# A change to a kernel

A Trainium2 kernel in raw Bass. Each change is traced through the code before it is run; then its result is given, and at the end why.

## The inputs

From the reference program:

~~~python
kernel_name = 'mk_xattn_ffn_d1_seqx_r4_0d354f'
~~~

The reference program's inputs, by name, type and shape:

~~~text
x: float32 [4, 512, 256]
ctx_1024: float32 [4, 512, 256]
mask_Bx1x1xS2_ff0: float32 [4, 1, 1, 512]
L0_xattn_W_Q: float32 [16, 256, 64]
L0_xattn_W_K: float32 [16, 256, 64]
L0_xattn_W_V: float32 [16, 256, 64]
L0_xattn_W_O: float32 [16, 64, 256]
L0_xattn_b_Q: float32 [16, 64]
L0_xattn_b_K: float32 [16, 64]
L0_xattn_b_V: float32 [16, 64]
L0_xattn_b_O: float32 [256]
L0_ffn_shared_w1: float32 [512, 256]
L0_ffn_shared_w2: float32 [256, 512]
L0_ffn_expert_w1: float32 [8, 512, 256]
L0_ffn_expert_w2: float32 [8, 256, 512]
L0_ffn_router_w: float32 [8, 256]
L0_ffn_ln_gamma: float32 [256]
L0_ffn_ln_beta: float32 [256]
~~~

## The kernel

This version passes the check below. Parts that the changes do not touch are left out, as marked.

~~~python
from contextlib import ExitStack
import concourse.bass as bass
from concourse import mybir
F32 = mybir.dt.float32
F32R = mybir.dt.float32r
ALU = mybir.AluOpType
ACT = mybir.ActivationFunctionType
AX = mybir.AxisListType
P = 128
B, S, D = 4, 512, 256
T = B * S
NT = T // P
KT = D // P
H, DH = 16, 64
HP = H // 2
QT = S // P
# ... lines 17 to 21 left out
SCALE = float(DH) ** -0.5
W8 = 1.0 / SCALE
FAR = -1e30
S_OFF = [P * i * (i + 1) // 2 for i in range(QT)]
S_W = [P * (i + 1) for i in range(QT)]
S_ALL = P * QT * (QT + 1) // 2
T_UNITS = [[0], [1, 3], [2]]
T_W = [S - P * j for j in range(QT)]
T_OFF = {0: 0, 1: T_W[0], 3: T_W[0] + T_W[1], 2: T_W[0] + T_W[1] + T_W[3]}
# ... lines 31 to 37 stand in the diff
            return ctx.enter_context(nc.sbuf_tensor(name, shape, dt))
        def sem(name):
            return ctx.enter_context(nc.semaphore(name))
        xh, xl = sb("xh", [P, KT, T], F32R), sb("xl", [P, KT, T], F32R)
        ch, cl = sb("ch", [P, KT, T], F32R), sb("cl", [P, KT, T], F32R)
        xin = sb("xin", [P, 2, QT, D])
        cin = sb("cin", [P, 2, KT, S])
        ident = sb("ident", [P, P])
        maskb = sb("maskb", [P, S])
        seen = sb("seen", [P, P])
        ignore = sb("ignore", [P, P])
        madd = sb("madd", [P, B, S_ALL])
        stats = sb("stats", [P, QT, 6])
        mv = sb("mv", [P, QT, 2])
        var_eps = sb("var_eps", [P, QT])
        neg_half = sb("neg_half", [P, QT])
# ... lines 54 to 60 stand in the diff
        NSB = 4
        sc = sb("sc", [P, NSB, S_ALL])
        mx = sb("mx", [P, NSB, QT])
        nm = sb("nm", [P, NSB, QT])
        rs = sb("rs", [P, NSB, QT])
        rc = sb("rc", [P, NSB, QT])
        ph, pl = sb("ph", [P, 2, S_ALL], F32R), sb("pl", [P, 2, S_ALL], F32R)
        zz = sb("zz", [P, 2, S])
        sps = ctx.enter_context(nc.psum_tensor("sps", [P, 3, 512], F32))
        tps = ctx.enter_context(nc.psum_tensor("tps", [P, 2, 512], F32))
        zps = ctx.enter_context(nc.psum_tensor("zps", [P, 512], F32))
        pps = ctx.enter_context(nc.psum_tensor("pps", [P, 2, 512], F32))
        SB_ = [(0, 0), (0, P), (1, 0), (2, 0)]
# ... lines 74 to 103 stand in the diff
                    sp.wait_ge(s_xt, b - 1)
# ... lines 105 to 129 stand in the diff
            pool.wait_ge(s_gp, 3)
            pool.affine_select(out=seen[:], in_=seen[:], compare_op=ALU.is_ge, fill=0.0, base=0,
                               pattern=[[-1, P]], channel_multiplier=1).then_inc(s_gp, 1)
            pool.affine_select(out=ignore[:], in_=ignore[:], compare_op=ALU.is_ge, fill=W8 * IGNORE, base=0,
                               pattern=[[-1, P]], channel_multiplier=1).then_inc(s_gp, 1)
            for b in range(B):
                k = b % 2
                pool.wait_ge(s_ve, b + 1)
                pool.tensor_tensor(rstd[:], var_eps[:], neg_half[:], ALU.pow).then_inc(s_rstd, 1)
# ... lines 139 to 146 stand in the diff
                pool.wait_ge(s_gp, 5 + 8 * b + 4)
                for i in range(QT):
                    dg = madd[:, b, S_OFF[i] + P * i:S_OFF[i] + P * (i + 1)]
# ... lines 150 to 172 stand in the diff
                    pe.wait_ge(s_xl, b)
                for kt in range(KT):
                    for t in range(QT):
                        last = pe.transpose(pps[:, kt, t * P:(t + 1) * P], xin[:, b % 2, t, kt * P:(kt + 1) * P], ident[:])
                last.then_inc(s_xt, 1)
# ... lines 178 to 262 stand in the diff
                cols = slice(b * S, (b + 1) * S)
                act.wait_ge(s_cin[b % 2], 16 * (b // 2 + 1))
# ... lines 265 to 323 stand in the diff
                for k in range(2):
                    dve.memset(buf[DH:P, k, 0, :].bitcast(F32), 0.0).then_inc(s_zero, 1)
                    dve.memset(buf[0:DH, k, 1, :].bitcast(F32), 0.0).then_inc(s_zero, 1)
            for b in range(B):
# ... lines 328 to 334 left out
                dve.tensor_scalar(var_eps[:], mv[:, :, 1], EPS, None, ALU.add).then_inc(s_ve, 1)
                dve.wait_ge(s_rstd, b + 1)
                for t in range(QT):
                    dve.tensor_scalar(xin[:, b % 2, t, :], xin[:, b % 2, t, :], mv[:, t, 0:1], rstd[:, t:t + 1],
                                      ALU.subtract, ALU.mult).then_inc(s_xn, 1)
                dve.wait_ge(s_xh, b + 1)
# ... lines 341 to 420 stand in the diff
        ht = ctx.enter_context(nc.sbuf_tensor("ht", [P, KT, T], F32))
        gate = ctx.enter_context(nc.sbuf_tensor("gate", [P, B, QT, NE + 1], F32))
        router(nc, ap, zt, x2, ht, gate)
        expert_loop(nc, ap, x2, ht, gate, out)
def router(nc, ap, zt, x2, ht, gate):
    ctx = ExitStack()
    with ctx:
        def sb(name, shape, dt=F32):
            return ctx.enter_context(nc.sbuf_tensor(name, shape, dt))
        def sem(name):
            return ctx.enter_context(nc.semaphore(name))
        ident = sb("ident2", [P, P])
# ... lines 433 to 438 stand in the diff
        hs = sb("hs", [P, KT, S])
        stats = sb("stats2", [P, QT, 6])
        mv = sb("mv2", [P, QT, 2])
# ... lines 442 to 447 left out
        ops = ctx.enter_context(nc.psum_tensor("ops", [P, 2, 512], F32))
        hps = ctx.enter_context(nc.psum_tensor("hps", [P, 2, 512], F32))
        rps = ctx.enter_context(nc.psum_tensor("rps", [P, QT, NE], F32))
        r_in, r_gp, r_x = sem("r_in"), sem("r_gp"), sem("r_x")
# ... lines 452 to 457 stand in the diff
             r_log: 1, r_e: 1, r_ez: 1, r_res: 4, r_h: 1}
        def at(turn, s, k):
            return turn * C[s] + (C[s] + k)
# ... lines 461 to 467 stand in the diff
                sp.dma_start(xg[:], ap["x"].rearrange("(b t p) d -> b p t d", b=B, p=P)[b]).then_inc(r_x, 16)
                zv = zt.rearrange("h p (b t q) -> b t p h q", b=B, q=P)
                for t in range(QT):
                    sp.wait_ge(r_o, at(b, r_o, max(t - 1, 0)))
                    sp.dma_start(zs[:, t % 2], zv[b, t]).then_inc(r_z[t % 2], 16)
        @block.gpsimd
        def _(pool):
            for s, c in C.items():
                pool.sem_inc(s, c)
# ... lines 477 to 479 left out
            for b in range(B):
                pool.memset(gate[:, b, :, 0:1], 1.0).then_inc(r_gp, 1)
            with pool.Fori(0, B) as b:
                for k in range(2):
                    pool.wait_ge(r_ve, at(b, r_ve, k + 1))
# ... lines 485 to 494 stand in the diff
                    last.then_inc(r_o, 1)
                pe.wait_ge(r_h, at(b, r_h, 1))
                pe.wait_ge(r_hc, at(b, r_hc, 0))
                for kt in range(KT):
                    for t in range(QT):
                        last = pe.transpose(hps[:, kt, t * P:(t + 1) * P], hg[:, t, kt * P:(kt + 1) * P], ident[:])
                last.then_inc(r_ht, 1)
                pe.wait_ge(r_hc, at(b, r_hc, 1))
                pe.wait_ge(r_ez, at(b, r_ez, 0))
                for t in range(QT):
                    for kt in range(KT):
                        last = pe.matmul(rps[:, t, :], hs[:, kt, t * P:(t + 1) * P], wr[:, kt, :], start=(kt == 0), stop=(kt == 1))
                last.then_inc(r_log, 1)
        @block.scalar
        def _(act):
            with act.Fori(0, B) as b:
                act.wait_ge(r_ht, at(b, r_ht, 1))
                act.wait_ge(r_log, at(b, r_log, 0))
                act.activation(hs[:], hps[:], ACT.Copy).then_inc(r_hc, 1)
                act.wait_ge(r_hc, at(b, r_hc, 1))
                act.activation(ht[:].rearrange("p k (b n) -> p k b n", b=B)[:, :, b, :], hs[:], ACT.Copy).then_inc(r_hd, 1)
                act.wait_ge(r_e, at(b, r_e, 1))
# ... lines 517 to 524 stand in the diff
                    count[0] += 1
                    ins.then_inc(r_dve, 1)
                    dve.wait_ge(r_dve, at(b, r_dve, count[0]))
                def row(k):
                    return rows[:, k:k + 1, :].to_broadcast([P, QT, D])
                def norm(src, dst, k):
                    for t in range(QT):
                        link(dve.bn_stats(stats[:, t, :], src[:, t, :]))
                    dve.sem_inc(r_passed, 1)
                    for t in range(QT):
                        link(dve.bn_aggr(mv[:, t, :], stats[:, t, :]))
                        dve.sem_inc(r_passed, 1)
                    dve.tensor_scalar(ve[:], mv[:, :, 1], EPS, None, ALU.add).then_inc(r_ve, 1)
                    dve.wait_ge(r_pow, at(b, r_pow, k + 1))
                    for t in range(QT):
                        link(dve.tensor_scalar(dst[:, t, :], src[:, t, :], mv[:, t, 0:1], rstd[:, t:t + 1],
                                               ALU.subtract, ALU.mult))
# ... lines 542 to 553 left out
                mx, em, es, ix, pr = (tiny[:, n] for n in range(5))
# ... lines 555 to 572 left out
def expert_loop(nc, ap, x2, ht, gate, out):
    ctx = ExitStack()
    with ctx:
        def sb(name, shape, dt=F32):
            return ctx.enter_context(nc.sbuf_tensor(name, shape, dt))
        def sem(name):
            return ctx.enter_context(nc.semaphore(name))
# ... lines 580 to 588 left out
        sps = ctx.enter_context(nc.psum_tensor("sps3", [P, 2, 512], F32))
        fps = ctx.enter_context(nc.psum_tensor("fps", [P, 4, 512], F32))
        yps = ctx.enter_context(nc.psum_tensor("yps", [P, 2, 512], F32))
# ... lines 592 to 594 left out
        C = {e_w: 32, e_dve: 9, e_abs: 2, e_sum: 1, e_t: 1, e_f: 16, e_g: 16, e_y: 16, e_ym: 16, e_acc: 16}
        def at(turn, s, k):
            return turn * C[s] + (C[s] + k)
# ... lines 598 to 613 left out
        def _(pe):
            pe.wait_ge(e_one, 1)
            with pe.Fori(0, NE + 1) as e:
# ... lines 617 to 627 left out
                for c in range(B):
                    for j in range(FT):
                        pe.wait_ge(e_g, at(e, e_g, max(4 * c + j - 3, 0)))
                        for kt in range(KT):
                            last = pe.matmul(fps[:, j, :], t1[:, kt, j * P:(j + 1) * P], ht[:, kt, c * S:(c + 1) * S],
# ... lines 633 to 635 left out
                    for t in range(QT):
                        n = 4 * c + t
                        pe.wait_ge(e_ym, at(e, e_ym, max(n - 1, 0)))
                        for j in range(FT):
                            last = pe.matmul(yps[:, n % 2, 0:D], g[:, c % 2, j, t * P:(t + 1) * P], t2[:, j, :],
# ... lines 641 to 651 left out
        def _(dve):
            with dve.Fori(0, NE + 1) as e:
# ... lines 654 to 673 left out
                link(dve.scalar_tensor_tensor(out=a2[:], in0=w2[:], scalar=-1.0, in1=hb2, op0=ALU.mult, op1=ALU.is_gt))
                dve.tensor_tensor(t2[:], t2[:], a2[:], ALU.subtract).then_inc(e_t, 1)
                for n in range(NT):
# ... lines 677 to 680 left out
                    dve.scalar_tensor_tensor(out=y[:, n % 2, :], in0=yps[:, n % 2, 0:D], scalar=gate[:, c, t, bass.ds(e, 1)],
                                             in1=s2b[:], op0=ALU.mult, op1=ALU.mult).then_inc(e_ym, 1)
                    dve.wait_ge(e_ym, at(e, e_ym, n + 1))
                    dve.tensor_tensor(x2[:, c, t, :], x2[:, c, t, :], y[:, n % 2, :], ALU.add).then_inc(e_acc, 1)
def kernel(**inputs):
    import numpy as _np
    import concourse.bacc as _bacc
    from concourse import mybir as _mybir
    from concourse.bass_utils import run_bass_kernel_spmd as _run
    a = {k: _np.asarray(v) for k, v in inputs.items()}
# ... lines 691 to 704 stand in the diff
        "w1": c(_np.concatenate([a[ffn + "shared_w1"][None], a[ffn + "expert_w1"]]).reshape(NE + 1, F, KT, P).transpose(0, 3, 2, 1)),
        "w2": c(_np.concatenate([a[ffn + "shared_w2"][None], a[ffn + "expert_w2"]]).reshape(NE + 1, D, FT, P).transpose(0, 3, 2, 1)),
        "wr": c(a[ffn + "router_w"].reshape(NE, KT, P).transpose(2, 1, 0)),
    }
    nc = _bacc.Bacc("TRN2", target_bir_lowering=False, num_devices=1)
# ... lines 710 to 716 stand in the diff
~~~

## The check

Each version is built for the chip and then run in the instruction-level simulator with its race detector on. The run must end, and the outputs must be finite and agree with the reference within bounds. A version can fail by a data race, a semaphore race, a deadlock, NaN or inf, wrong values, a read of memory that it has not written, or a refusal by the build. The simulator fills memory that was never written with NaN and refuses most reads of bytes that still belong to an earlier tile. The race detector takes semaphore waits and drains, with what follows from them, as order. Queue order serves between TensorE's matmuls and transposes, except in the row-tile case below; on another engine it does not order a compute instruction's write after an earlier compute instruction's read, whatever the distance. It also counts as data races, when nothing orders them, two engines on one PSUM bank and 32-partition quadrant, reads included; two matmuls from different row tiles of one tiling mode into one bank and quadrant; and two Pool instructions in which different Q7 cores both read or both write the same 16 partitions, the cores being counted from each operand's start partition. A wait on an engine's compute instruction covers its earlier compute instructions. Most reads of SBUF or PSUM bytes last written under another tensor's name are refused, padding included.

## Change 1, to the kernel above

~~~diff
--- before.py
+++ after.py
@@ -31,7 +31,7 @@
 def wait_alone(eng, s, value, passed):
     eng.wait_ge(s, value)
     eng.sem_inc(passed, 1)
-def attention(nc, x, ctx_t, mask, wkqv, bqkv, ident_d, zt):
+def attention(nc, x, ctx_t, mask, wkqv, bkq_d, ident_d, zt):
     ctx = ExitStack()
     with ctx:
         def sb(name, shape, dt=F32):
@@ -54,7 +54,8 @@
         rstd = sb("rstd", [P, QT])
         wraw = sb("wraw", [P, 3, KT, P])
         wh, wl = sb("wh", [P, 3, KT, P], F32R), sb("wl", [P, 3, KT, P], F32R)
-        bias = sb("bias", [P, 2, 4])
+        bias = sb("bias", [P, HP, 2])
+        bkq = sb("bkq", [P, 2])
         kh, kl = sb("kh", [P, 2, S], F32R), sb("kl", [P, 2, S], F32R)
         qh, ql = sb("qh", [P, 2, 2, S], F32R), sb("ql", [P, 2, 2, S], F32R)
         vv = sb("vv", [P, 2, QT, 2, 2 * DH], F32R)
@@ -74,30 +75,51 @@
         s_const = sem("s_const")
         s_xin = [sem(f"s_xin{k}") for k in range(2)]
         s_cin = [sem(f"s_cin{k}") for k in range(2)]
-        s_w, s_bias = sem("s_w"), [sem("s_bias0"), sem("s_bias1")]
-        s_zero = sem("s_zero")
-        s_gp = sem("s_gp")
+        s_zero, s_gp, s_tab, passed = sem("s_zero"), sem("s_gp"), sem("s_tab"), sem("passed")
         s_bn, s_agg, s_ve, s_rstd, s_xn = (sem(n) for n in ("s_bn", "s_agg", "s_ve", "s_rstd", "s_xn"))
         s_xt, s_xh, s_xl, s_chi, s_clo = (sem(n) for n in ("s_xt", "s_xh", "s_xl", "s_chi", "s_clo"))
-        s_tab = sem("s_tab")
-        s_wh, s_wl = sem("s_wh"), sem("s_wl")
+        s_wkq, s_wv, s_skq, s_sv = (sem(n) for n in ("s_wkq", "s_wv", "s_skq", "s_sv"))
         s_proj, s_hi, s_lo = sem("s_proj"), sem("s_hi"), sem("s_lo")
         s_sc, s_dg, s_max, s_nm, s_exp, s_rc, s_nrm = (sem(n) for n in ("s_sc", "s_dg", "s_max", "s_nm", "s_exp", "s_rc", "s_nrm"))
         s_t, s_ph, s_pl, s_z, s_zc, s_za = (sem(n) for n in ("s_t", "s_ph", "s_pl", "s_z", "s_zc", "s_za"))
         s_zo = [sem("s_zo0"), sem("s_zo1")]
-        passed = sem("passed")
         NH = 2 * B
-        C = {s_w: 16, s_bias[0]: 16, s_wh: 1, s_wl: 1,
-             s_proj: 3 * B, s_hi: 4 * B, s_lo: 4 * B, s_sc: 3 * NH, s_dg: 2 * NH, s_max: 4 * NH, s_nm: NH,
-             s_exp: 4 * NH, s_rc: NH, s_nrm: 4 * NH, s_t: 3 * NH, s_ph: 3 * NH, s_pl: 3 * NH,
-             s_z: NH, s_zc: NH, s_za: NH, s_zo[0]: 16 * B // 2, s_zo[1]: 16 * B // 2}
+        C = {s_wkq: 16, s_wv: 16, s_skq: 3, s_sv: 2, s_proj: 3 * B, s_hi: 4 * B, s_lo: 4 * B,
+             s_sc: 3 * NH, s_dg: 2 * NH, s_max: 4 * NH, s_nm: NH, s_exp: 4 * NH, s_rc: NH, s_nrm: 4 * NH,
+             s_t: 3 * NH, s_ph: 3 * NH, s_pl: 3 * NH, s_z: NH, s_zc: NH, s_za: NH,
+             s_zo[0]: 16 * B // 2, s_zo[1]: 16 * B // 2}
         def at(turn, s, k):
             return turn * C[s] + (C[s] + k)
-        steps = range(-4, NH)
+        K_, Q_, V_ = 0, 1, 2
+        def unit(which, u):
+            return 3 * (u - 1) if which == V_ else 3 * (u - 3) + 1 + which
+        def split(index):
+            return 4 * (index // 3) + (1, 2, 4)[index % 3] + (index < unit(V_, -1))
+        def projected(index):
+            return index + 1 + (index < unit(V_, -1))
+        START = dict(C)
+        START[s_proj] += unit(K_, 0) + 1
+        START[s_hi] += 4 * (unit(K_, 0) // 3) + 1 + 1
+        START[s_lo] = START[s_hi]
+        def step_projections(k, last):
+            which = (K_, Q_) if k % 2 else (V_,)
+            u = (k + 5) // 2 if k % 2 else (k + 2) // 2
+            return [(w, u) for w in which if 0 <= u < (B if last else B + 3)]
+        def schedule(eng, step):
+            for k in range(-5, 0):
+                step(0, k, False)
+            with eng.Fori(0, HP - 1) as hp:
+                for k in range(NH):
+                    step(hp, k, False)
+            for k in range(NH):
+                step(HP - 1, k, True)
+        def head(n, last):
+            return 0 <= n < (NH if last else NH + 3)
         block = ctx.enter_context(nc.Block())
         @block.sync
         def _(sp):
             sp.dma_start(ident[:], ident_d).then_inc(s_const, 16)
+            sp.dma_start(bias[:], bkq_d).then_inc(s_const, 16)
             for b in range(B):
                 k = b % 2
                 if b >= 2:
@@ -105,25 +127,32 @@
                     sp.wait_ge(s_clo, b - 1)
                 sp.dma_start(xin[:, k], x[b * S:(b + 1) * S, :].rearrange("(t p) d -> p t d", p=P)).then_inc(s_xin[k], 16)
                 sp.dma_start(cin[:, k], ctx_t[:, :, b * S:(b + 1) * S]).then_inc(s_cin[k], 16)
+                if b == 0:
+                    sp.dma_start(wraw[:, 0:2], wkqv[0, :, 0:2]).then_inc(s_wkq, 16)
+                    sp.dma_start(wraw[:, 2], wkqv[0, :, 2]).then_inc(s_wv, 16)
             for b in range(B):
                 if b:
                     sp.wait_ge(s_tab, b)
                 sp.dma_start(maskb[:], mask[b]).then_inc(s_const, 16)
-                sp.wait_ge(s_const, 16 * (b + 2))
-            with sp.Fori(0, HP) as hp:
-                sp.wait_ge(s_wl, at(hp, s_wl, 0))
-                sp.dma_start(wraw[:], wkqv[hp]).then_inc(s_w, 16)
-                sp.wait_ge(s_za, at(hp, s_za, 0))
-                sp.dma_start(bias[:, 0], bqkv[hp]).then_inc(s_bias[0], 16)
+                sp.wait_ge(s_const, 16 * (b + 3))
+            def turn(hp, last):
+                if not last:
+                    sp.wait_ge(s_skq, at(hp, s_skq, C[s_skq]))
+                    sp.dma_start(wraw[:, 0:2], wkqv[hp + 1, :, 0:2]).then_inc(s_wkq, 16)
+                    sp.wait_ge(s_sv, at(hp, s_sv, C[s_sv]))
+                    sp.dma_start(wraw[:, 2], wkqv[hp + 1, :, 2]).then_inc(s_wv, 16)
                 for u in range(B):
                     sp.wait_ge(s_za, at(hp, s_za, 2 * u + 2))
                     sp.dma_start(zt[hp, :, u * S:(u + 1) * S], zz[:, u % 2]).then_inc(s_zo[u % 2], 16)
+            with sp.Fori(0, HP - 1) as hp:
+                turn(hp, False)
+            turn(HP - 1, True)
             for k in range(2):
                 sp.wait_ge(s_zo[k], C[s_zo[k]] * (HP + 1))
         @block.gpsimd
         def _(pool):
-            for s, c in C.items():
-                pool.sem_inc(s, c)
+            for s in C:
+                pool.sem_inc(s, START[s])
             pool.memset(seen[:], 1.0).then_inc(s_gp, 1)
             pool.memset(ignore[:], 0.0).then_inc(s_gp, 1)
             pool.memset(neg_half[:], -0.5).then_inc(s_gp, 1)
@@ -139,8 +168,26 @@
                 pool.wait_ge(s_chi, b + 1)
                 pool.tensor_tensor(cl[:, :, b * S:(b + 1) * S], cin[:, k], ch[:, :, b * S:(b + 1) * S].bitcast(F32),
                                    ALU.subtract).then_inc(s_clo, 1)
+            def split_kq(turn, version):
+                wait_alone(pool, s_wkq, at(turn, s_wkq, 16 * (version + 1)), passed)
+                if version:
+                    wait_alone(pool, s_lo, at(turn, s_lo, split(unit(Q_, B - 1))), passed)
+                pool.tensor_copy(bkq[:], bias[:, turn + version, 0:2]).then_inc(s_skq, 1)
+                pool.tensor_copy(wh[:, 0:2], wraw[:, 0:2]).then_inc(s_skq, 1)
+                pool.wait_ge(s_skq, at(turn, s_skq, C[s_skq] * version + 2))
+                pool.tensor_tensor(wl[:, 0:2], wraw[:, 0:2], wh[:, 0:2].bitcast(F32), ALU.subtract).then_inc(s_skq, 1)
+            def split_v(turn, version):
+                wait_alone(pool, s_wv, at(turn, s_wv, 16 * (version + 1)), passed)
+                if version:
+                    wait_alone(pool, s_proj, at(turn, s_proj, projected(unit(V_, B - 1))), passed)
+                pool.tensor_copy(wh[:, 2], wraw[:, 2]).then_inc(s_sv, 1)
+                pool.wait_ge(s_sv, at(turn, s_sv, C[s_sv] * version + 1))
+                pool.tensor_tensor(wl[:, 2], wraw[:, 2], wh[:, 2].bitcast(F32), ALU.subtract).then_inc(s_sv, 1)
+            pool.wait_ge(s_const, 32)
+            split_kq(0, 0)
+            split_v(0, 0)
             for b in range(B):
-                pool.wait_ge(s_const, 16 * (b + 2))
+                pool.wait_ge(s_const, 16 * (b + 3))
                 for i in range(QT):
                     pool.tensor_scalar(madd[:, b, S_OFF[i]:S_OFF[i] + S_W[i]], maskb[:, 0:S_W[i]], W8, None,
                                        ALU.mult).then_inc(s_gp, 1)
@@ -150,23 +197,12 @@
                     pool.tensor_tensor(dg, dg, ignore[:], ALU.add).then_inc(s_gp, 1)
                 pool.wait_ge(s_gp, 5 + 8 * b + 8)
                 pool.sem_inc(s_tab, 1)
-            with pool.Fori(0, HP) as hp:
-                def nrm(n):
-                    wait_alone(pool, s_rc, at(hp, s_rc, n + 1), passed)
-                    for i in range(QT):
-                        e = sc[:, n % NSB, S_OFF[i]:S_OFF[i] + S_W[i]]
-                        pool.tensor_scalar(e, e, rc[:, n % NSB, i:i + 1], None, ALU.mult).then_inc(s_nrm, 1)
-                pool.wait_ge(s_w, at(hp, s_w, 16))
-                wait_alone(pool, s_proj, at(hp, s_proj, 0), passed)
-                pool.tensor_copy(wh[:], wraw[:]).then_inc(s_wh, 1)
-                pool.wait_ge(s_wh, at(hp, s_wh, 1))
-                pool.tensor_tensor(wl[:], wraw[:], wh[:].bitcast(F32), ALU.subtract).then_inc(s_wl, 1)
-                for k in steps:
-                    if 0 <= k + 1 < NH:
-                        nrm(k + 1)
+            with pool.Fori(0, HP - 1) as hp:
+                split_kq(hp, 1)
+                split_v(hp, 1)
         @block.tensor
         def _(pe):
-            pe.wait_ge(s_const, 16)
+            pe.wait_ge(s_const, 32)
             for b in range(B):
                 pe.wait_ge(s_xn, 4 * (b + 1))
                 if b:
@@ -178,85 +214,80 @@
             pe.wait_ge(s_xl, B)
             pe.wait_ge(s_clo, B)
             pe.wait_ge(s_zero, 8)
-            with pe.Fori(0, HP) as hp:
-                def project(u, which):
-                    n = 3 * u + which
-                    before = n - 2
-                    done = {0: 1, 1: 3, 2: 4}
-                    if before >= 0:
-                        pe.wait_ge(s_lo, at(hp, s_lo, 4 * (before // 3) + done[before % 3]))
-                    else:
-                        pe.wait_ge(s_lo, at(hp, s_lo, 0))
-                    dst = pps[:, n % 2, :]
-                    cols = slice(u * S, (u + 1) * S)
-                    if which < 2:
-                        a, al = (ch, cl) if which == 0 else (xh, xl)
-                        g = 0
-                        for kt in range(KT):
-                            for w_, a_ in ((wh, a), (wh, al), (wl, a)):
-                                last = pe.matmul(dst, w_[:, which, kt, :], a_[:, kt, cols], start=(g == 0), stop=(g == 5))
-                                g += 1
-                    else:
-                        for t in range(QT):
-                            g = 0
-                            tc_ = slice(u * S + t * P, u * S + (t + 1) * P)
-                            for kt in range(KT):
-                                for w_, a_ in ((wh, ch), (wl, ch), (wh, cl)):
-                                    last = pe.matmul(dst[:, t * P:(t + 1) * P], a_[:, kt, tc_], w_[:, 2, kt, :],
-                                                     start=(g == 0), stop=(g == 5))
-                                    g += 1
-                    last.then_inc(s_proj, 1)
-                def scores(n):
-                    u, s = n // 2, n % 2
-                    pe.wait_ge(s_lo, at(hp, s_lo, 4 * u + 3))
-                    for i in range(QT):
-                        bank, col = SB_[i]
-                        if i != 1:
-                            left = 4 * (n - 1) + (2, 2, 3, 4)[i]
-                            pe.wait_ge(s_max, at(hp, s_max, max(left, 0)))
-                        dst = sps[:, bank, col:col + S_W[i]]
-                        qs = slice(i * P, (i + 1) * P)
-                        for g, (a, k_) in enumerate(((qh, kh), (qh, kl), (ql, kh))):
-                            last = pe.matmul(dst, a[:, u % 2, s, qs], k_[:, u % 2, 0:S_W[i]], start=(g == 0), stop=(g == 2))
-                        if i != 0:
-                            last.then_inc(s_sc, 1)
-                def turn_probs(n):
-                    pe.wait_ge(s_nrm, at(hp, s_nrm, 4 * n + 4))
-                    for m, unit in enumerate(T_UNITS):
-                        g = 3 * n + m
-                        pe.wait_ge(s_pl, at(hp, s_pl, max(g - 1, 0)))
-                        col = 0
-                        for j in unit:
-                            for i in range(j, QT):
-                                last = pe.transpose(tps[:, g % 2, col:col + P],
-                                                    sc[:, n % NSB, S_OFF[i] + j * P:S_OFF[i] + (j + 1) * P], ident[:])
-                                col += P
-                        last.then_inc(s_t, 1)
-                def values(n):
-                    u, s = n // 2, n % 2
-                    pe.wait_ge(s_za, at(hp, s_za, max(n, 0)))
-                    if s == 0:
-                        pe.wait_ge(s_lo, at(hp, s_lo, 4 * u + 4))
-                    pe.wait_ge(s_pl, at(hp, s_pl, 3 * n + 3))
-                    for g, (j, p_) in enumerate((j, p_) for j in range(QT) for p_ in (ph, pl)):
-                        last = pe.matmul(zps[:, j * P:S], vv[:, u % 2, j, s, :], p_[:, n % 2, T_OFF[j]:T_OFF[j] + T_W[j]],
-                                         start=(g == 0), stop=(g == 7))
-                    last.then_inc(s_z, 1)
-                pe.wait_ge(s_wl, at(hp, s_wl, 1))
-                for k in steps:
-                    if k >= 0:
-                        turn_probs(k)
-                    if 0 <= k + 2 < NH:
-                        scores(k + 2)
-                    if k >= 0:
-                        values(k)
-                    u, odd = (k + 4) // 2, (k + 4) % 2
-                    if u < B:
-                        if odd:
-                            project(u, 2)
-                        else:
-                            project(u, 0)
-                            project(u, 1)
+            def project(turn, which, u):
+                n = unit(which, u)
+                if which == K_ and u in (0, B):
+                    pe.wait_ge(s_skq, at(turn, s_skq, C[s_skq] * (u // B + 1)))
+                if which == V_ and u in (0, B):
+                    pe.wait_ge(s_sv, at(turn, s_sv, C[s_sv] * (u // B + 1)))
+                if n >= unit(K_, 1):
+                    pe.wait_ge(s_lo, at(turn, s_lo, split(n - 2)))
+                dst = pps[:, n % 2, :]
+                u %= B
+                if which == V_:
+                    for t in range(QT):
+                        tokens = slice(u * S + t * P, u * S + (t + 1) * P)
+                        terms = [(a_[:, kt, tokens], w_[:, V_, kt, :]) for kt in range(KT)
+                                 for a_, w_ in ((ch, wh), (ch, wl), (cl, wh))]
+                        for g, (a_, w_) in enumerate(terms):
+                            last = pe.matmul(dst[:, t * P:(t + 1) * P], a_, w_, start=(g == 0), stop=(g == len(terms) - 1))
+                else:
+                    high_in, low_in = (ch, cl) if which == K_ else (xh, xl)
+                    tokens = slice(u * S, (u + 1) * S)
+                    terms = [(w_[:, which, kt, :], a_[:, kt, tokens]) for kt in range(KT)
+                             for w_, a_ in ((wh, high_in), (wh, low_in), (wl, high_in))]
+                    for g, (w_, a_) in enumerate(terms):
+                        last = pe.matmul(dst, w_, a_, start=(g == 0), stop=(g == len(terms) - 1))
+                last.then_inc(s_proj, 1)
+            def scores(turn, n):
+                u, s = n // 2, n % 2
+                if s == 0:
+                    pe.wait_ge(s_lo, at(turn, s_lo, split(unit(Q_, u))))
+                for i in range(QT):
+                    bank, col = SB_[i]
+                    if i != 1:
+                        pe.wait_ge(s_max, at(turn, s_max, 4 * (n - 1) + (2, 2, 3, 4)[i]))
+                    dst = sps[:, bank, col:col + S_W[i]]
+                    queries = slice(i * P, (i + 1) * P)
+                    terms = ((qh, kh), (qh, kl), (ql, kh))
+                    for g, (q_, k_) in enumerate(terms):
+                        last = pe.matmul(dst, q_[:, u % 2, s, queries], k_[:, u % 2, 0:S_W[i]],
+                                         start=(g == 0), stop=(g == len(terms) - 1))
+                    if i != 0:
+                        last.then_inc(s_sc, 1)
+            def turn_probs(turn, n):
+                pe.wait_ge(s_nrm, at(turn, s_nrm, 4 * n + 4))
+                for m, tiles in enumerate(T_UNITS):
+                    g = 3 * n + m
+                    pe.wait_ge(s_pl, at(turn, s_pl, g - 1))
+                    col = 0
+                    for j in tiles:
+                        for i in range(j, QT):
+                            last = pe.transpose(tps[:, g % 2, col:col + P],
+                                                sc[:, n % NSB, S_OFF[i] + j * P:S_OFF[i] + (j + 1) * P], ident[:])
+                            col += P
+                    last.then_inc(s_t, 1)
+            def values(turn, n):
+                u, s = n // 2, n % 2
+                pe.wait_ge(s_za, at(turn, s_za, n))
+                if s == 0:
+                    pe.wait_ge(s_lo, at(turn, s_lo, split(unit(V_, u))))
+                pe.wait_ge(s_pl, at(turn, s_pl, 3 * n + 3))
+                terms = [(j, p_) for j in range(QT) for p_ in (ph, pl)]
+                for g, (j, p_) in enumerate(terms):
+                    last = pe.matmul(zps[:, j * P:S], vv[:, u % 2, j, s, :], p_[:, n % 2, T_OFF[j]:T_OFF[j] + T_W[j]],
+                                     start=(g == 0), stop=(g == len(terms) - 1))
+                last.then_inc(s_z, 1)
+            def step(turn, k, last_turn):
+                if k >= 0:
+                    turn_probs(turn, k)
+                for which, u in step_projections(k, last_turn):
+                    project(turn, which, u)
+                if k >= 0:
+                    values(turn, k)
+                if head(k + 3, last_turn):
+                    scores(turn, k + 3)
+            schedule(pe, step)
         @block.scalar
         def _(act):
             for b in range(B):
@@ -265,59 +296,52 @@
                 act.activation(ch[:, :, cols], cin[:, b % 2], ACT.Copy).then_inc(s_chi, 1)
                 act.wait_ge(s_xt, b + 1)
                 act.activation(xh[:, :, cols], pps[:, :, :], ACT.Copy).then_inc(s_xh, 1)
-            with act.Fori(0, HP) as hp:
-                def high(u, which):
-                    n = 3 * u + which
-                    act.wait_ge(s_proj, at(hp, s_proj, n + 1))
-                    src = pps[:, n % 2, :]
-                    if which == 0:
-                        act.wait_ge(s_sc, at(hp, s_sc, max(3 * (2 * u - 2), 0)))
-                        act.activation(kh[:, u % 2, :], src, ACT.Identity, bias=bias[:, 0, 1:2]).then_inc(s_hi, 1)
-                    elif which == 1:
-                        for s in range(2):
-                            rows = slice(s * DH, (s + 1) * DH)
-                            act.activation(qh[rows, u % 2, s, :], src[rows, :], ACT.Identity,
-                                           bias=bias[rows, 0, 0:1]).then_inc(s_hi, 1)
-                    else:
-                        act.wait_ge(s_z, at(hp, s_z, max(2 * u - 2, 0)))
-                        act.activation(vv[:, u % 2, :, :, 0:DH], src.rearrange("p (t s d) -> p t s d", t=QT, s=2),
-                                       ACT.Copy).then_inc(s_hi, 1)
-                def exps(n):
-                    act.wait_ge(s_nm, at(hp, s_nm, n + 1))
-                    for i in range(QT):
-                        e = sc[:, n % NSB, S_OFF[i]:S_OFF[i] + S_W[i]]
-                        act.activation(e, e, ACT.Exp, bias=nm[:, n % NSB, i:i + 1], scale=SCALE,
-                                       accum_out=rs[:, n % NSB, i:i + 1]).then_inc(s_exp, 1)
-                def probs_high(n):
-                    act.wait_ge(s_z, at(hp, s_z, max(n - 1, 0)))
-                    for m, unit in enumerate(T_UNITS):
-                        g = 3 * n + m
-                        act.wait_ge(s_t, at(hp, s_t, g + 1))
-                        w = sum(T_W[j] for j in unit)
-                        o = T_OFF[unit[0]]
-                        act.activation(ph[:, n % 2, o:o + w], tps[:, g % 2, 0:w], ACT.Copy).then_inc(s_ph, 1)
-                def z_copy(n):
-                    u, s = n // 2, n % 2
-                    rows = slice(s * DH, (s + 1) * DH)
-                    act.wait_ge(s_z, at(hp, s_z, n + 1))
-                    if s == 0:
-                        act.wait_ge(s_zo[u % 2], at(hp, s_zo[u % 2], max(16 * (u // 2), 0)))
-                    act.activation(zz[rows, u % 2, :], zps[0:DH, :], ACT.Identity, bias=bias[rows, 0, 2:3]).then_inc(s_zc, 1)
-                act.wait_ge(s_bias[0], at(hp, s_bias[0], 16))
-                for k in steps:
-                    if k >= 0:
-                        probs_high(k)
-                    if 0 <= k + 2 < NH:
-                        exps(k + 2)
-                    if k >= 0:
-                        z_copy(k)
-                    u, odd = (k + 4) // 2, (k + 4) % 2
-                    if u < B:
-                        if odd:
-                            high(u, 2)
-                        else:
-                            high(u, 0)
-                            high(u, 1)
+            def high(turn, which, u):
+                n = unit(which, u)
+                act.wait_ge(s_proj, at(turn, s_proj, projected(n)))
+                src = pps[:, n % 2, :]
+                if which == K_:
+                    act.wait_ge(s_sc, at(turn, s_sc, 3 * (2 * u - 2)))
+                    act.activation(kh[:, u % 2, :], src, ACT.Identity, bias=bkq[:, K_:K_ + 1]).then_inc(s_hi, 1)
+                elif which == Q_:
+                    for s in range(2):
+                        rows = slice(s * DH, (s + 1) * DH)
+                        act.activation(qh[rows, u % 2, s, :], src[rows, :], ACT.Identity,
+                                       bias=bkq[rows, Q_:Q_ + 1]).then_inc(s_hi, 1)
+                else:
+                    act.wait_ge(s_z, at(turn, s_z, 2 * u - 2))
+                    act.activation(vv[:, u % 2, :, :, 0:DH], src.rearrange("p (t s d) -> p t s d", t=QT, s=2),
+                                   ACT.Copy).then_inc(s_hi, 1)
+            def exps(turn, n):
+                act.wait_ge(s_nm, at(turn, s_nm, n + 1))
+                for i in range(QT):
+                    e = sc[:, n % NSB, S_OFF[i]:S_OFF[i] + S_W[i]]
+                    act.activation(e, e, ACT.Exp, bias=nm[:, n % NSB, i:i + 1], scale=SCALE,
+                                   accum_out=rs[:, n % NSB, i:i + 1]).then_inc(s_exp, 1)
+            def probs_high(turn, n):
+                act.wait_ge(s_z, at(turn, s_z, n - 1))
+                for m, tiles in enumerate(T_UNITS):
+                    g = 3 * n + m
+                    act.wait_ge(s_t, at(turn, s_t, g + 1))
+                    w, o = sum(T_W[j] for j in tiles), T_OFF[tiles[0]]
+                    act.activation(ph[:, n % 2, o:o + w], tps[:, g % 2, 0:w], ACT.Copy).then_inc(s_ph, 1)
+            def z_copy(turn, n):
+                u, s = n // 2, n % 2
+                rows = slice(s * DH, (s + 1) * DH)
+                act.wait_ge(s_z, at(turn, s_z, n + 1))
+                if s == 0:
+                    act.wait_ge(s_zo[u % 2], at(turn, s_zo[u % 2], 16 * (u // 2)))
+                act.activation(zz[rows, u % 2, :], zps[0:DH, :], ACT.Copy).then_inc(s_zc, 1)
+            def step(turn, k, last_turn):
+                if k >= 0:
+                    probs_high(turn, k)
+                if head(k + 1, last_turn):
+                    exps(turn, k + 1)
+                for which, u in step_projections(k, last_turn):
+                    high(turn, which, u)
+                if k >= 0:
+                    z_copy(turn, k)
+            schedule(act, step)
         @block.vector
         def _(dve):
             for buf in (qh, ql):
@@ -341,80 +365,76 @@
                 cols = slice(b * S, (b + 1) * S)
                 dve.tensor_tensor(xl[:, :, cols], pps[:, :, :], xh[:, :, cols].bitcast(F32), ALU.subtract).then_inc(s_xl, 1)
             dve.wait_ge(s_tab, B)
-            with dve.Fori(0, HP) as hp:
-                def low(u, which):
-                    n = 3 * u + which
-                    src = pps[:, n % 2, :]
-                    if which == 0:
-                        dve.wait_ge(s_hi, at(hp, s_hi, 4 * u + 1))
-                        dve.scalar_tensor_tensor(out=kl[:, u % 2, :], in0=src, scalar=bias[:, 0, 1:2],
-                                                 in1=kh[:, u % 2, :].bitcast(F32), op0=ALU.add, op1=ALU.subtract).then_inc(s_lo, 1)
-                    elif which == 1:
-                        dve.wait_ge(s_hi, at(hp, s_hi, 4 * u + 3))
-                        for s in range(2):
-                            rows = slice(s * DH, (s + 1) * DH)
-                            dve.scalar_tensor_tensor(out=ql[rows, u % 2, s, :], in0=src[rows, :], scalar=bias[rows, 0, 0:1],
-                                                     in1=qh[rows, u % 2, s, :].bitcast(F32), op0=ALU.add,
-                                                     op1=ALU.subtract).then_inc(s_lo, 1)
-                    else:
-                        dve.wait_ge(s_hi, at(hp, s_hi, 4 * u + 4))
-                        dve.tensor_tensor(vv[:, u % 2, :, :, DH:2 * DH], src.rearrange("p (t s d) -> p t s d", t=QT, s=2),
-                                          vv[:, u % 2, :, :, 0:DH].bitcast(F32), ALU.subtract).then_inc(s_lo, 1)
-                def masked_max(n):
-                    u = n // 2
-                    dve.wait_ge(s_t, at(hp, s_t, max(3 * (n - NSB + 1), 0)))
-                    dve.wait_ge(s_sc, at(hp, s_sc, 3 * n + 1))
-                    dg = sps[:, 0, 0:2 * 256].rearrange("p (a c) -> p a c", a=2)[:, :, 0:P]
-                    sb2 = seen[:].rearrange("p (a c) -> p a c", a=1).to_broadcast([P, 2, P])
-                    dve.tensor_tensor(dg, dg, sb2, ALU.mult).then_inc(s_dg, 1)
-                    wait_alone(dve, s_dg, at(hp, s_dg, 2 * n + 1), passed)
-                    for i in range(QT):
-                        if i == 2:
-                            dve.wait_ge(s_sc, at(hp, s_sc, 3 * n + 3))
-                            dg = sps[:, 1:3, :].rearrange("p a c -> p (a c)")[:, 256:256 + 640 + P]
-                            dg = bass.AP(dg.tensor, dg.offset, [list(dg.ap[0]), [640, 2], [1, P]])
-                            dve.tensor_tensor(dg, dg, sb2, ALU.mult).then_inc(s_dg, 1)
-                            wait_alone(dve, s_dg, at(hp, s_dg, 2 * n + 2), passed)
-                        bank, col = SB_[i]
-                        dve.tensor_tensor_reduce(out=sc[:, n % NSB, S_OFF[i]:S_OFF[i] + S_W[i]],
-                                                 in0=sps[:, bank, col:col + S_W[i]],
-                                                 in1=madd[:, u, S_OFF[i]:S_OFF[i] + S_W[i]],
-                                                 scale=1.0, scalar=-3.0e38, op0=ALU.add, op1=ALU.max,
-                                                 accum_out=mx[:, n % NSB, i:i + 1]).then_inc(s_max, 1)
-                    dve.wait_ge(s_max, at(hp, s_max, 4 * n + 4))
-                    dve.tensor_scalar(nm[:, n % NSB, :], mx[:, n % NSB, :], -SCALE, None, ALU.mult).then_inc(s_nm, 1)
-                def recip(n):
-                    dve.wait_ge(s_exp, at(hp, s_exp, 4 * n + 4))
-                    dve.reciprocal(rc[:, n % NSB, :], rs[:, n % NSB, :]).then_inc(s_rc, 1)
-                def probs_low(n):
-                    for m, unit in enumerate(T_UNITS):
-                        g = 3 * n + m
-                        dve.wait_ge(s_ph, at(hp, s_ph, g + 1))
-                        w = sum(T_W[j] for j in unit)
-                        o = T_OFF[unit[0]]
-                        dve.tensor_tensor(pl[:, n % 2, o:o + w], tps[:, g % 2, 0:w], ph[:, n % 2, o:o + w].bitcast(F32),
-                                          ALU.subtract).then_inc(s_pl, 1)
-                def z_add(n):
-                    u, s = n // 2, n % 2
-                    rows = slice(s * DH, (s + 1) * DH)
-                    dve.wait_ge(s_zc, at(hp, s_zc, n + 1))
-                    dve.tensor_tensor(zz[rows, u % 2, :], zps[DH:P, :], zz[rows, u % 2, :], ALU.add).then_inc(s_za, 1)
-                for k in steps:
-                    if 0 <= k + 1 < NH:
-                        recip(k + 1)
-                    if k >= 0:
-                        probs_low(k)
-                    if 0 <= k + 2 < NH:
-                        masked_max(k + 2)
-                    if k >= 0:
-                        z_add(k)
-                    u, odd = (k + 4) // 2, (k + 4) % 2
-                    if u < B:
-                        if odd:
-                            low(u, 2)
-                        else:
-                            low(u, 0)
-                            low(u, 1)
+            seen2 = seen[:].rearrange("p (a c) -> p a c", a=1).to_broadcast([P, 2, P])
+            def low(turn, which, u):
+                n = unit(which, u)
+                src = pps[:, n % 2, :]
+                dve.wait_ge(s_hi, at(turn, s_hi, split(n)))
+                if which == K_:
+                    dve.scalar_tensor_tensor(out=kl[:, u % 2, :], in0=src, scalar=bkq[:, K_:K_ + 1],
+                                             in1=kh[:, u % 2, :].bitcast(F32), op0=ALU.add, op1=ALU.subtract).then_inc(s_lo, 1)
+                elif which == Q_:
+                    for s in range(2):
+                        rows = slice(s * DH, (s + 1) * DH)
+                        dve.scalar_tensor_tensor(out=ql[rows, u % 2, s, :], in0=src[rows, :], scalar=bkq[rows, Q_:Q_ + 1],
+                                                 in1=qh[rows, u % 2, s, :].bitcast(F32), op0=ALU.add,
+                                                 op1=ALU.subtract).then_inc(s_lo, 1)
+                else:
+                    dve.tensor_tensor(vv[:, u % 2, :, :, DH:2 * DH], src.rearrange("p (t s d) -> p t s d", t=QT, s=2),
+                                      vv[:, u % 2, :, :, 0:DH].bitcast(F32), ALU.subtract).then_inc(s_lo, 1)
+            def masked_max(turn, n):
+                u = (n // 2) % B
+                dve.wait_ge(s_t, at(turn, s_t, 3 * (n - NSB + 1)))
+                dve.wait_ge(s_sc, at(turn, s_sc, 3 * n + 1))
+                dg = sps[:, 0, 0:2 * 256].rearrange("p (a c) -> p a c", a=2)[:, :, 0:P]
+                dve.tensor_tensor(dg, dg, seen2, ALU.mult).then_inc(s_dg, 1)
+                wait_alone(dve, s_dg, at(turn, s_dg, 2 * n + 1), passed)
+                for i in range(QT):
+                    if i == 2:
+                        dve.wait_ge(s_sc, at(turn, s_sc, 3 * n + 3))
+                        dg = sps[:, 1:3, :].rearrange("p a c -> p (a c)")[:, 256:256 + 640 + P]
+                        dg = bass.AP(dg.tensor, dg.offset, [list(dg.ap[0]), [640, 2], [1, P]])
+                        dve.tensor_tensor(dg, dg, seen2, ALU.mult).then_inc(s_dg, 1)
+                        wait_alone(dve, s_dg, at(turn, s_dg, 2 * n + 2), passed)
+                    bank, col = SB_[i]
+                    dve.tensor_tensor_reduce(out=sc[:, n % NSB, S_OFF[i]:S_OFF[i] + S_W[i]],
+                                             in0=sps[:, bank, col:col + S_W[i]],
+                                             in1=madd[:, u, S_OFF[i]:S_OFF[i] + S_W[i]],
+                                             scale=1.0, scalar=-3.0e38, op0=ALU.add, op1=ALU.max,
+                                             accum_out=mx[:, n % NSB, i:i + 1]).then_inc(s_max, 1)
+                dve.wait_ge(s_max, at(turn, s_max, 4 * n + 4))
+                dve.tensor_scalar(nm[:, n % NSB, :], mx[:, n % NSB, :], -SCALE, None, ALU.mult).then_inc(s_nm, 1)
+            def normalise(turn, n):
+                dve.wait_ge(s_exp, at(turn, s_exp, 4 * n + 4))
+                dve.reciprocal(rc[:, n % NSB, :], rs[:, n % NSB, :]).then_inc(s_rc, 1)
+                dve.wait_ge(s_rc, at(turn, s_rc, n + 1))
+                for i in range(QT):
+                    e = sc[:, n % NSB, S_OFF[i]:S_OFF[i] + S_W[i]]
+                    dve.tensor_scalar(e, e, rc[:, n % NSB, i:i + 1], None, ALU.mult).then_inc(s_nrm, 1)
+            def probs_low(turn, n):
+                for m, tiles in enumerate(T_UNITS):
+                    g = 3 * n + m
+                    dve.wait_ge(s_ph, at(turn, s_ph, g + 1))
+                    w, o = sum(T_W[j] for j in tiles), T_OFF[tiles[0]]
+                    dve.tensor_tensor(pl[:, n % 2, o:o + w], tps[:, g % 2, 0:w], ph[:, n % 2, o:o + w].bitcast(F32),
+                                      ALU.subtract).then_inc(s_pl, 1)
+            def z_add(turn, n):
+                u, s = n // 2, n % 2
+                rows = slice(s * DH, (s + 1) * DH)
+                dve.wait_ge(s_zc, at(turn, s_zc, n + 1))
+                dve.tensor_tensor(zz[rows, u % 2, :], zps[DH:P, :], zz[rows, u % 2, :], ALU.add).then_inc(s_za, 1)
+            def step(turn, k, last_turn):
+                if k >= 0:
+                    probs_low(turn, k)
+                if head(k + 2, last_turn):
+                    masked_max(turn, k + 2)
+                if head(k + 1, last_turn):
+                    normalise(turn, k + 1)
+                for which, u in step_projections(k, last_turn):
+                    low(turn, which, u)
+                if k >= 0:
+                    z_add(turn, k)
+            schedule(dve, step)
 def experts(nc, ap, zt, out):
     with ExitStack() as ctx:
         x2 = ctx.enter_context(nc.sbuf_tensor("x2", [P, B, QT, D], F32))
@@ -433,6 +453,8 @@
         wo = sb("wo", [P, HP, D])
         rows = sb("rows", [P, 3, D])
         wr = sb("wr", [P, KT, NE])
+        bv = sb("bv", [P, HP])
+        bvw = sb("bvw", [P, HP, P])
         zs = sb("zs", [P, 2, HP, P])
         xg = sb("xg", [P, QT, D])
         hg = sb("hg", [P, QT, D])
@@ -452,6 +474,7 @@
         r_z = [sem("r_z0"), sem("r_z1")]
         r_o, r_dve, r_ve, r_pow, r_ht, r_hc, r_hd, r_log, r_e, r_ez = (sem(n) for n in (
             "r_o", "r_dve", "r_ve", "r_pow", "r_ht", "r_hc", "r_hd", "r_log", "r_e", "r_ez"))
+        r_bv, r_bo = sem("r_bv"), sem("r_bo")
         r_res, r_h, r_passed = sem("r_res"), sem("r_h"), sem("r_passed")
         NLINK = 38
         C = {r_x: 16, r_z[0]: 32, r_z[1]: 32, r_o: 4, r_dve: NLINK, r_ve: 2, r_pow: 2, r_ht: 1, r_hc: 1, r_hd: 1,
@@ -461,7 +484,7 @@
         block = ctx.enter_context(nc.Block())
         @block.sync
         def _(sp):
-            for d, s in ((ident, "ident"), (wo, "wo"), (rows, "rows"), (wr, "wr")):
+            for d, s in ((ident, "ident"), (wo, "wo"), (rows, "rows"), (wr, "wr"), (bv, "bv")):
                 sp.dma_start(d[:], ap[s]).then_inc(r_in, 16)
             with sp.Fori(0, B) as b:
                 sp.wait_ge(r_h, at(b, r_h, 0))
@@ -485,10 +508,16 @@
                     pool.tensor_tensor(rstd[:], ve[:], neg_half[:], ALU.pow).then_inc(r_pow, 1)
         @block.tensor
         def _(pe):
-            pe.wait_ge(r_in, 64)
+            pe.wait_ge(r_in, 80)
+            pe.wait_ge(r_bv, 1)
+            for h in range(HP):
+                last = pe.matmul(ops[:, 1, 0:D], bvw[:, h, :], wo[:, h, :], start=(h == 0), stop=(h == HP - 1))
+            last.then_inc(r_bo, 1)
             with pe.Fori(0, B) as b:
                 for t in range(QT):
                     pe.wait_ge(r_z[t % 2], at(b, r_z[t % 2], 16 * (t // 2 + 1)))
+                    if t == 1:
+                        pe.wait_ge(r_bv, 2)
                     pe.wait_ge(r_res, at(b, r_res, max(t - 1, 0)))
                     for h in range(HP):
                         last = pe.matmul(ops[:, t % 2, 0:D], zs[:, t % 2, h, :], wo[:, h, :], start=(h == 0), stop=(h == HP - 1))
@@ -517,8 +546,12 @@
                 act.activation(small[:, 1], small[:, 0], ACT.Exp).then_inc(r_ez, 1)
         @block.vector
         def _(dve):
-            dve.wait_ge(r_in, 64)
+            dve.wait_ge(r_in, 80)
             dve.wait_ge(r_gp, 1 + NE + B)
+            dve.tensor_copy(bvw[:], bv[:].rearrange("p (h o) -> p h o", o=1).to_broadcast([P, HP, P])).then_inc(r_bv, 1)
+            dve.wait_ge(r_bo, 1)
+            dve.tensor_tensor(rows[:, 0, :], rows[:, 0, :], ops[:, 1, 0:D], ALU.add).then_inc(r_bv, 1)
+            dve.wait_ge(r_bv, 2)
             with dve.Fori(0, B) as b:
                 count = [0]
                 def link(ins):
@@ -691,14 +724,15 @@
     c = _np.ascontiguousarray
     wkqv = _np.stack([a[f"L0_xattn_W_{n}"] for n in "KQV"])
     wkqv = wkqv.reshape(3, HP, 2, KT, P, DH).transpose(1, 4, 0, 3, 2, 5)
-    bqkv = _np.stack([a[f"L0_xattn_b_{n}"] for n in "QKVV"]).reshape(4, HP, P).transpose(1, 2, 0)
+    bkq = _np.stack([a[f"L0_xattn_b_{n}"] for n in "KQ"]).reshape(2, HP, P).transpose(2, 1, 0)
     ffn = "L0_ffn_"
     arrays = {
         "x": c(a["x"].reshape(T, D)),
         "ctx_t": c(a["ctx_1024"].reshape(T, KT, P).transpose(2, 1, 0)),
         "mask": c(_np.broadcast_to(a["mask_Bx1x1xS2_ff0"].reshape(B, 1, S), (B, P, S))),
         "wkqv": c(wkqv.reshape(HP, P, 3, KT, P)),
-        "bqkv": c(bqkv),
+        "bkq": c(bkq),
+        "bv": c(a["L0_xattn_b_V"].reshape(HP, P).T),
         "ident": _np.eye(P, dtype=_np.float32),
         "wo": c(a["L0_xattn_W_O"].reshape(HP, P, D).transpose(1, 0, 2)),
         "rows": c(_np.broadcast_to(_np.stack([a["L0_xattn_b_O"], a[ffn + "ln_gamma"], a[ffn + "ln_beta"]]), (P, 3, D))),
@@ -710,7 +744,7 @@
     ap = {n: nc.dram_tensor(f"in_{n}", v.shape, _mybir.dt.from_np(v.dtype), kind="ExternalInput").ap() for n, v in arrays.items()}
     out = nc.dram_tensor("out", (T, D), _mybir.dt.float32, kind="ExternalOutput").ap()
     zt = nc.dram_tensor("zt", (HP, P, T), _mybir.dt.float32, kind="Internal").ap()
-    attention(nc, ap["x"], ap["ctx_t"], ap["mask"], ap["wkqv"], ap["bqkv"], ap["ident"], zt)
+    attention(nc, ap["x"], ap["ctx_t"], ap["mask"], ap["wkqv"], ap["bkq"], ap["ident"], zt)
     experts(nc, ap, zt, out)
     r = _run(nc, [{f"in_{n}": v for n, v in arrays.items()}], core_ids=[0])
     return _np.asarray(r.results[0]["out"]).reshape(B, S, D)
~~~

### Trace

1. The hunks in order.
- Signature and SBUF: `bias` becomes `[P, HP, 2]`; `bkq` `[P, 2]` is new.
- Semaphores: `s_wkq, s_wv, s_skq, s_sv` replace `s_w, s_bias, s_wh, s_wl`; `unit`, `split`, `projected`, `START` and `schedule` are new.
- Sync: bias is loaded on `s_const`; `wraw` is loaded in two parts, one turn ahead.
- Pool: preloads use START; `split_kq` and `split_v` are new; `nrm` is removed.
- PE, ACT, DVE: software pipeline across turns on `pps`, `sps`, `tps`, `zps`; normalisation moves to DVE; z loses its bias.
- Router: `bv`, `bvw`, `r_bv`, `r_bo`; b_V·W_O is added to `rows[:, 0]` through `ops` bank 1; `r_in` 64 becomes 80.
- Host: arrays `bkq` and `bv`.

2. Does the numbering match the issue order? `unit` gives K0=-8, Q0=-7, K1=-5, Q1=-4, V0=-3, K2=-2, Q2=-1, V1=0, K3=1, Q3=2, V2=3, K4=4, V3=6, V4=9, Q6=11. `step_projections` issues k=-5: K0,Q0; -4: none; -3: K1,Q1; -2: V0; -1: K2,Q2; 0: V1; 1: K3,Q3; 3: K4,Q4; 6: V4; 7: K6,Q6. The next turn's k=0 issues V1. V4=9 is V0+12 and C[s_proj] is 12, so turns join. The last turn stops at V3. Only index -6 is missing.

3. Are the counts right with that gap? START[s_proj]=12-7=5; K0 raises it to 6, and `projected(-8)`=-6 gives 12-6=6. K1 makes 8, and `projected(-5)`=-4 gives 8. START[s_hi]=16-12+2=6; K0 makes 7, `split(-8)`=-9 gives 7. Q0 makes 9 (`split`=-7), K1 10 (-6), Q1 12 (-4), V0 13 (-3), Q2 16 (0). Exact.

4. Can a `pps` bank be overwritten early around the gap? Banks: K0 0, Q0 1, K1 1, Q1 0, V0 1. K1 waits `split(-7)`=-7, Q0's low part, the last reader of bank 1. Q1 waits `split(-6)`=-8+1=-7, which covers K0. K0 and Q0 have no `s_lo` wait, but PE has `pe.wait_ge(s_xl, B)`, behind the preamble's ACT and DVE reads. In steady state unit n waits for n-2. ACT and DVE reads of one bank are ordered by `s_hi`. Closed.

5. Weight splits. Turn 0: `s_wkq` holds START 16 plus DMA 16 = 32, and `at(0, s_wkq, 16)`=32. The initial DMA is unordered with Pool's preload; can the wait be met wrongly? 32 needs both contributions, and the next DMA on `s_wkq` waits `s_skq` at 3+3=6, behind this wait. Closed.
In turn hp, version 1 waits for 16hp+48, the (hp+2)th DMA. It then waits `split(unit(Q_,3))`=4, the low part of Q3: behind it are every K/Q matmul of the turn and every ACT and DVE read of `bkq`. PE for K4 waits `at(hp,s_skq,6)`=3hp+9 = 3+3+3(hp+1). ACT reads `bkq` behind `s_proj`, DVE behind `s_hi`.
`split_v` waits `projected(6)`=7, V3's matmuls; V4 waits 2hp+6 = 2+2+2(hp+1). Sync refills `wraw[:, 2]` after `s_sv` 2hp+4. For hp=6 the split prepares turn 7, the last. Within each split, `wl` waits for `wh`: 3t+3+3v+2, and 2t+2+2v+1.

6. `s_const`: can the mask DMA supply part of the 32 that PE and Pool await? Before issuing mask 0, Sync waits `s_xt` for b=2, and PE raises `s_xt` only after `pe.wait_ge(s_const, 32)`. So ident and bias have fully landed first. Mask b gives 16*(b+3): 48 for b=0. Closed.

7. Score path. PE at step k issues `scores(k+3)`: scores(0) at -3, scores(10) at 7, scores(3) in the next turn's step 0. DVE runs `masked_max(k+2)`, then `normalise(k+1)`; ACT runs `exps(k+1)`.
Head 0's `s_max` wait is 32-2=30, under the preload of 32. Bank 0 waits for two maxima of head n-1, bank 1 for three, bank 2 for four; the double-bank `dg` update precedes the third.
Reuse of `sc[n%4]`: `masked_max(n)` waits `3*(n-3)` turns, so `turn_probs(n-4)` is complete. That chain passes through `s_nrm`, so it also covers old `mx`, `nm`, `rs` and `rc` reads. On the same engine, `normalise` waits `s_rc` n+1 between the reciprocal and its use. That matters because the Trainium skill's VectorE page says the drain does not make a `[P,1]` result safe for the next instruction.

8. Reuse of kh, qh and vv. `high` for K waits `3*(2u-2)`: K2 waits for 6, scores 0 and 1, the readers of slot 0; K3 for 12; K6 for 30, scores up to 9, issued at step 6. Q follows K on ACT behind the same wait. V waits `2u-2` values: V4 for 6, and values(5) was issued at step 5. DVE's low writes follow through `s_hi`. B is even, so `u % 2` joins across turns; `(n // 2) % B` selects the right `madd`.

9. Can the queues cycle? Step 0: PE turns probs 0 (normalise(0) was DVE step -1), projects V1 after K2's low, runs values(0) after probs_low(0), then scores(3) after masked_max(2). DVE step 0 needs scores(2) from PE step -1 and exps(1), whose nm came at DVE step -1. ACT's V1 high precedes `z_copy(0)`.
Middle, k=3: K4 needs `split_kq`, which needs Q3's low (DVE step 1) and a DMA issued early in the turn. k=6: V4 needs V3's matmuls from step 4. Pool reaches the next turn's K/Q split only after V, and its trigger is that turn's step 1. In the last turn heads stop at 7. No cycle.

10. Outputs. `values(n)` waits `s_za` n, behind both `zps` readers. `z_copy` waits 16*(u//2) on a semaphore of 32 per turn, so `zz` reuse waits for its store. `tps` unit g waits g-1 low copies; `ph` waits n-1 values, and `pl` follows `s_ph`. Across turns these negative offsets name the preceding turn.

11. Is the folded bias the same mathematics? Earlier z got b_V after normalised probabilities, so adding b_V·W_O once is equal. `bv` is `[P,HP]` from `reshape(HP,P).T`, matching `wo`'s partition order; `bvw[:, h, :]` repeats it over 128 columns, so each output row is the whole sum. `rows[:, 0]` is b_O. The host `bkq` transpose is `[P,HP,2]` in order K,Q, matching K_=0, Q_=1.
Order: DVE waits `r_in` 80 (five DMAs), raises `r_bv` to 1; PE writes bank 1, raises `r_bo`; DVE adds and reaches 2. PE at t=0 uses bank 0; at t=1 it waits `r_bv` 2. No collision or early overwrite.

12. Legality and space. Pool touches only SBUF. DVE's fold reads one PSUM operand. Dynamic `bias[:, hp+1, 0:2]` keeps partitions in dim 0. The router gains about 4 KiB of `bvw`, where `wo` and `zs` are 8 KiB each and `x2` and `ht` 16 KiB each. Attention's large tensors sum near 193,500 bytes, well below 208 KiB. Lines 442-447 and 555-572 are left out and are not judged.

13. No fault was found. The riskiest new access is Pool overwriting `bkq` and `wh[:, 0:2]` in mid-turn; the wait on `s_lo` at `split(unit(Q_, B - 1))` closes it, and PE's `s_skq` wait closes the other side. The forecast is a pass, with residual risk in the builder's treatment of the dynamic bias index and in the semaphore preloads.

Verdict before the run: it passes the check (chance of passing: 86 in 100).

### Result

The version deadlocked.

~~~text
DeadlockException: Deadlock detected!
simulate(): machine quiescent with 45 timeline(s) still parked — deadlock:
  core 0 I-1351: parked on SemWait { wait: SyncWait { sync_type: semaphore, id: 125, ant_name: Some("s_lo"), wait_mode: sem_ge_imm, wait_value: Some(134), wait_reg: None }, receive_overhead_ns: 29 }
  core 0 I-1368: parked on DeviceAcq
~~~

## Trying a fix

The message shows two of 45 parked timelines. The first waits for `s_lo` at 134: turn 7 starts at 7*16+16 = 128, so the offset is 6, which is `split(4)`, awaited by PE in `project` before V3, unit 6. But `step_projections` drops K4 and Q4 in the last turn, so DVE raises V1 1, K3 1, Q3 2, V2 1: 133 at most. The added lines of `split` and `projected` still count the dropped units. Behind this wait lie three more: ACT awaits `s_proj` offset 7 where 5 come, DVE `s_hi` 9 where 6 come, and `values(6)` `s_lo` 9 where 6 come. This repair subtracts the dropped units from the last turn's counts only. The arithmetic is mended at all four waits.

~~~diff
--- before.py
+++ after.py
@@ -94,8 +94,12 @@
         def unit(which, u):
             return 3 * (u - 1) if which == V_ else 3 * (u - 3) + 1 + which
-        def split(index):
-            return 4 * (index // 3) + (1, 2, 4)[index % 3] + (index < unit(V_, -1))
-        def projected(index):
-            return index + 1 + (index < unit(V_, -1))
+        def dropped(index, turn):
+            if isinstance(turn, int) and turn == HP - 1:
+                return min(max(index - unit(V_, B - 2), 0), 2)
+            return 0
+        def split(index, turn=0):
+            return 4 * (index // 3) + (1, 2, 4)[index % 3] + (index < unit(V_, -1)) - (0, 1, 3)[dropped(index, turn)]
+        def projected(index, turn=0):
+            return index + 1 + (index < unit(V_, -1)) - dropped(index, turn)
         START = dict(C)
         START[s_proj] += unit(K_, 0) + 1
@@ -222,5 +226,5 @@
                     pe.wait_ge(s_sv, at(turn, s_sv, C[s_sv] * (u // B + 1)))
                 if n >= unit(K_, 1):
-                    pe.wait_ge(s_lo, at(turn, s_lo, split(n - 2)))
+                    pe.wait_ge(s_lo, at(turn, s_lo, split(n - 2, turn)))
                 dst = pps[:, n % 2, :]
                 u %= B
@@ -272,5 +276,5 @@
                 pe.wait_ge(s_za, at(turn, s_za, n))
                 if s == 0:
-                    pe.wait_ge(s_lo, at(turn, s_lo, split(unit(V_, u))))
+                    pe.wait_ge(s_lo, at(turn, s_lo, split(unit(V_, u), turn)))
                 pe.wait_ge(s_pl, at(turn, s_pl, 3 * n + 3))
                 terms = [(j, p_) for j in range(QT) for p_ in (ph, pl)]
@@ -299,5 +303,5 @@
             def high(turn, which, u):
                 n = unit(which, u)
-                act.wait_ge(s_proj, at(turn, s_proj, projected(n)))
+                act.wait_ge(s_proj, at(turn, s_proj, projected(n, turn)))
                 src = pps[:, n % 2, :]
                 if which == K_:
@@ -370,5 +374,5 @@
                 n = unit(which, u)
                 src = pps[:, n % 2, :]
-                dve.wait_ge(s_hi, at(turn, s_hi, split(n)))
+                dve.wait_ge(s_hi, at(turn, s_hi, split(n, turn)))
                 if which == K_:
                     dve.scalar_tensor_tensor(out=kl[:, u % 2, :], in0=src, scalar=bkq[:, K_:K_ + 1],
~~~

In turn 7 PE now awaits `s_lo` 133 before V3, which V2's low part supplies and which covers Q3, the last user of bank 0. ACT then waits for `s_proj` offset 5, DVE for `s_hi` 6 and `values(6)` for `s_lo` 6, each raised exactly by V3. Looped turns keep their counts, provided that the loop variable is no Python int. A race or a fault in the router that the deadlock hid may still show; a pass is likely. Chance of passing: 86 in 100.

The patched version passed the check.

The pass confirms that the recounted thresholds can be met in turn 7 and that the looped turns keep their counts. For the latter `dropped` needs only that the `Fori` variable is not the Python int 7; the pass does not show what type it has. The patched version was not run on a chip. It cures the fault: no projection, head or overlap of the looped turns is given up. V3 awaits V2's low part at 5, although 4, Q3's, would free its bank. None of the four changed waits was tested alone.

## Why change 1 failed

The deciding rule is the code's arithmetic: a wait for at least a count ends only if that many increments are issued, and an index formula gives the right count only if it allows for every index below it that is not issued, as the printed one does for -6 alone. The hang page of the Trainium skill names unsatisfiable semaphore waits as a cause of hangs, so a chip would hang too. The earlier kernel ran all 12 units in each `Fori` turn, so no count skipped.

The trace in hindsight. Step 2 went wrong: "The last turn stops at V3. Only index -6 is missing." It had just listed K4=4 and V3=6, and K4 and Q4 both fall before V3 in the numbering, so indices 4 and 5 are missing as well in the last turn. Step 3 then wrote "Exact" after recounting only the prologue, up to Q2 at index -1.

Step 4 wrote "In steady state unit n waits for n-2" and closed the point without asking what n-2 is for V3 in the last turn. Step 9 examined K4 and V4 for a middle turn and closed the last turn with "heads stop at 7. No cycle", without a semaphore value.

Counting the units issued in turn 7, V1, K3, Q3, V2, V3, against each threshold would have shown the gap; the patched version mends all four waits that it reaches. Steps 5, 7 and 8 hold for the turns they count.

To carry over. When a software pipeline peels its last turn and drops units there, recount each semaphore threshold in that turn from the units really issued: an index formula that numbers past a dropped unit, and does not subtract that unit's increments, asks for increments that never come.
